# A change to a kernel

A Trainium2 kernel in raw Bass. Each change is traced through the code before it is run; then its result is given, and at the end why.

## The inputs

From the reference program:

~~~python
kernel_name = 'mk_seq_preln_d2_jaxref_r8_9fd5c4'
~~~

The reference program's inputs, by name, type and shape:

~~~text
L0_attn_hidden_states: float32 [1, 1024, 256]
L0_attn_w_qkv: float32 [256, 8192]
L0_attn_w_z: float32 [256, 4096]
L0_attn_w_b: float32 [256, 32]
L0_attn_w_a: float32 [256, 32]
L0_attn_conv_w: float32 [8192, 4]
L0_attn_dt_bias: float32 [32]
L0_attn_A_log: float32 [32]
L0_attn_norm_gamma: float32 [128]
L0_attn_w_out: float32 [4096, 256]
L0_ffn_W1: float32 [512, 256]
L0_ffn_b1: float32 [512]
L0_ffn_W2: float32 [512, 512]
L0_ffn_b2: float32 [512]
L0_ffn_W3: float32 [256, 512]
L0_ffn_b3: float32 [256]
L1_attn_Wq: float32 [256, 256]
L1_attn_bq: float32 [256]
L1_attn_Wk: float32 [256, 256]
L1_attn_bk: float32 [256]
L1_attn_Wv: float32 [256, 256]
L1_attn_bv: float32 [256]
L1_attn_Wo: float32 [256, 256]
L1_attn_bo: float32 [256]
L1_ffn_w_norm: float32 [256]
L1_ffn_w_router: float32 [256, 32]
L1_ffn_w_gate: float32 [32, 256, 176]
L1_ffn_w_up: float32 [32, 256, 176]
L1_ffn_w_down: float32 [32, 176, 256]
L1_ffn_sw_gate: float32 [256, 704]
L1_ffn_sw_up: float32 [256, 704]
L1_ffn_sw_down: float32 [704, 256]
L1_ffn_w_shared_gate: float32 [256, 1]
~~~

## The kernel

This version passes the check below. Parts that the changes do not touch are left out, as marked.

~~~python
from contextlib import ExitStack
import concourse.bass as bass
from concourse import mybir
ALU = mybir.AluOpType
ACT = mybir.ActivationFunctionType
AX_X = mybir.AxisListType.X
F32 = mybir.dt.float32
U32 = mybir.dt.uint32
P = 128
T = 1024
D = 256
KD = D // P
# ... lines 13 to 28 left out
    def sem(self, name, stage=None):
# ... lines 30 to 40 left out
def bc_mid(ap, n):
    p, m = ap.shape
    return ap.unsqueeze(1).to_broadcast([p, n, m])
# ... lines 44 to 46 left out
def layernorm_transposed(nc, a, x, hT, ident, eps, prefetch=None, rms_weight=None, weight_ready=None, xn=None, x_loaded=(), ident_loaded=None):
# ... lines 48 to 61 left out
    with nc.Block() as block:
# ... lines 63 to 67 left out
        def _(dve):
# ... lines 69 to 80 left out
            for t in range(NT):
                dve.tensor_scalar(ln[:, t], x[:, t], mv[:, t, 0:1], rstd[:, t:t + 1], ALU.subtract, ALU.mult).then_inc(s_ln, 1)
            if rms:
                dve.tensor_tensor(rstd2[:], rstd[:], rstd[:], ALU.mult).then_inc(s_rstd, 1)
                dve.wait_ge(s_rstd, 2)
                dve.tensor_tensor(rstd2[:], rstd2[:], mv[:, :, 1], ALU.mult).then_inc(s_rstd, 1)
# ... lines 87 to 94 left out
                for t in range(NT):
                    dve.scalar_tensor_tensor(xn[:, t], ln[:, t], rstd2[:, t:t + 1], rms_weight[:], ALU.mult, ALU.mult).then_inc(s_xn, 1)
# ... lines 97 to 106 left out
        def _(act):
            act.wait_ge(s_spread, 1)
            act.activation(root[:], spread[:], ACT.Sqrt).then_inc(s_root, 1)
            if rms:
                act.wait_ge(s_spread, 2)
                act.activation(root[:], spread[:], ACT.Sqrt).then_inc(s_root, 1)
# ... lines 113 to 123 left out
HK = 16
HD = 2
C = NT
IT = C * HD
BLK = 32
# ... lines 129 to 132 left out
STEPS = range(HK + 2)
INVERT = range(0, HK)
AHEAD = range(0, HK - 1)
SCAN = range(1, HK + 1)
FINISH = range(2, HK + 2)
class Uses:
    def __init__(self, sem, names, steps, before=0):
        self.sem, self.names = sem, names if callable(names) else (lambda h: names)
# ... lines 141 to 145 left out
    def base(self, h):
        return self.start[h]
    def done(self, h, name):
        return self.start[h] + list(self.names(h)).index(name) + 1
    def end(self, h):
        return self.start[h + 1]
# ... lines 152 to 155 left out
PLAN = [
    [("z0", 0)],
    [("p0", None)],
    [("norm_q", 0), ("p1", None)],
    [("z1", 3)],
    [("k0", 1), ("k1", 2)],
    [("v0", 1), ("v1", 2), ("v2", 3)],
    [("decay0", 3), ("decay1", 0), ("decay2", 1), ("decay3", 2), ("p2", None)],
    [("attn0", 1), ("p3", None)],
    [("flip0", 0)],
    [("kk0", 1), ("kk1", 3), ("v3", 2)],
    [("y6a", 3), ("y6b", 0), ("z2", 2), ("p4", None)],
    [],
    [("u6a", 3), ("u6b", 0)],
    [("p5", None)],
    [("y7_0", 0)],
    [("z3", 1)],
    [("flip1", 2), ("attn1", 3), ("p6", None)],
    [("p7", None), ("flip2", 1)],
    [("y7_1", 2), ("u7_0", 0)],
    [("flip3", 3)],
    [("out0", 1)],
    [("out1", 3), ("u7_1", 2)],
# ... lines 179 to 187 stand in the diff
    if name.startswith("flip") or name.startswith("out"):
        return h in FINISH
# ... lines 190 to 199 stand in the diff
        first = {"w_in": a.sb("w_in", [P, KD, 4 * P]), "w_ba": a.sb("w_ba", [P, KD, 64]), "conv_w": a.sb("conv_w", [P, HK, 4, 4]),
                 "dt_bias": a.sb("dt_bias", [P, 32]), "A_log": a.sb("A_log", [P, 32]), "gamma": a.sb("gamma", [P, 1]),
                 "own_row": a.sb("own_row", [P, BLK // 2, BLK])}
        loaded = {n: a.sem(f"{n}_loaded") for n in list(first) + CONSTS}
        x_loaded = [a.sem(f"x{i}_loaded") for i in range(4)]
# ... lines 205 to 225 left out
def heads(nc, outer, a, x, hT, consts, d, first, loaded):
# ... lines 227 to 232 left out
    S = a.sb("S", [P, HD, P])
# ... lines 234 to 240 left out
    k_norm, q_norm = a.sb("k_norm", [P, C]), a.sb("q_norm", [P, C])
    q_rows = a.sb("q_rows", [P, C, BLK])
    k_root = a.sb("k_root", [P, C])
# ... lines 244 to 250 left out
    kneg = [a.sb(f"kneg{i}", [P, C, P]) for i in range(2)]
    A0 = a.sb("A0", [P, BLK, BLK])
# ... lines 253 to 257 left out
    cb = a.sb("cb", [P, BLK])
# ... lines 259 to 277 left out
    def parts(ap, sizes):
        ap, at, out = ap.rearrange("p a b -> p (a b)"), 0, []
# ... lines 280 to 284 left out
    tot, diff, beta_by_e, beta_t, cum_t, ones, neg_rate = parts(z[:], [HK * IT, HK * IT, HK * IT, 2 * P, 4 * P, P, 32])
# ... lines 286 to 288 left out
    beta_t = beta_t.rearrange("p (half t) -> p half t", half=2)
# ... lines 290 to 293 left out
    s_beta, s_turned, s_bt = a.sem("beta_regrouped"), a.sem("beta_turned"), a.sem("beta_turned_copied")
# ... lines 295 to 302 left out
    bank = [a.psum([P, 4, P]) for i in range(4)]
    bank_a = a.psum([P, 4, P])
    bank_b = a.psum([P, 4, P])
    pair = a.psum([P, T])
    first_pairs = [pair, a.psum_banks[:, 0:2].rearrange("p a b -> p (a b)"), a.psum_banks[:, 2:4].rearrange("p a b -> p (a b)"),
                   a.psum_banks[:, 4:6].rearrange("p a b -> p (a b)")]
    def per_head(sem, *names, before=0, steps=INVERT):
        return Uses(a.sem(sem), names, steps, before)
    full = [Uses(a.sem(f"bank{b}_full"), lambda h, b=b: bank_plan(h, b), STEPS) for b in range(4)]
    free = [Uses(a.sem(f"bank{b}_free"), lambda h, b=b: bank_plan(h, b), STEPS) for b in range(4)]
    a_names = ["tx0", "su0"] + [f"{n}{c}" for c in range(1, C) for n in ("ks", "tx", "su")][:-1]
    b_names = ["o0"] + [f"{n}{c}" for c in range(1, C) for n in ("qs", "o")]
    a_full, a_free = per_head("scan_a_full", *a_names, steps=SCAN), per_head("scan_a_free", *a_names, steps=SCAN)
    b_full, b_free = per_head("scan_b_full", *b_names, steps=SCAN), per_head("scan_b_free", *b_names, steps=SCAN)
    dt_ready = per_head("dt_ready", *[f"dt{c}" for c in range(C - 1)], steps=SCAN)
    og_ready = per_head("og_ready", *[f"og{c}" for c in range(C)], steps=SCAN)
    sq_ready = per_head("squares_summed", *[f"sq{c}{e}" for c in range(C) for e in range(HD)], steps=SCAN)
    pair_full = per_head("pair_full", "0", "1", "2", "3", before=4, steps=AHEAD)
    pair_base = per_head("pair_base_written", "0", "1", "2", "3", before=4, steps=AHEAD)
    conv_done = per_head("conv_tap_done", *[f"{j}{t}" for j in range(4) for t in range(3)], before=12, steps=AHEAD)
    w_in_ready = per_head("w_in_loaded", "w", steps=AHEAD)
    w_z_ready = per_head("w_z_loaded", "w", steps=SCAN)
    w_o_ready = per_head("w_o_loaded", "w", steps=FINISH)
    k_ready = per_head("keys_ready", "k", before=1, steps=AHEAD)
    act_ready = per_head("silu_ready", "q", "sq", "v0", "v1")
    k_norm_ready = per_head("key_norm_ready", "0", "1", "2", "3")
    k_root_ready = per_head("key_root_ready", "it")
    q_norm_ready = per_head("query_norm_ready", "it")
    q_root_ready = per_head("query_root_ready", "it")
    s_rows = [a.sem(f"gate_rows{i}_loaded") for i in range(2)]
    s_ones, s_limit = a.sem("rows_of_ones"), a.sem("limit_written")
    dm_ready = per_head("decay_masked", "0", "1", "2", "3")
    kd_stored = per_head("kk_blocks_stored", "0", "1", "2", "3")
    blk_loaded = per_head("kk_blocks_loaded", "0", "1", "2", "3")
    cb_step = per_head("block_scale_step", "nd", "rnd", "cb", "turned")
# ... lines 338 to 344 stand in the diff
    normed = Uses(a.sem("outputs_normalised"), ["0", "1", "2", "3"], FINISH)
    tail_pow = per_head("tail_pow", "it", steps=FINISH)
    s_const = a.sem("constants_ready")
    s_first_kk, s_first_kneg = (a.sem(n) for n in ("first_kk", "first_kneg"))
    def flat(ap):
        return ap.rearrange("p a b -> p (a b)")
    def wait(eng, use, value, times=1):
        if value > 0:
            eng.wait_ge(use.sem, value * times)
    with nc.Block() as block:
        @block.sync
        def _(sp):
            def weights(name, use, h, tile):
                sp.dma_start(tile[:], d[name][h]).then_inc(use.sem, 16)
            def store_key_blocks(h):
                wait(sp, blk_loaded, blk_loaded.base(h), 16)
                for b in range(NB):
# ... lines 362 to 368 stand in the diff
                                 kd.rearrange("c b i j -> (c b) (i j)")).then_inc(blk_loaded.sem, 16)
            def gate_rows(h):
                for sign, rows in enumerate([row_to, row_from]):
                    src = cum_rows[sign, IT * h:IT * (h + 1)].rearrange("(g s) t -> g s t", g=4)
                    sp.dma_start(rows[h % 2][sign:P:32], src).then_inc(s_rows[h % 2], 16)
            sp.wait_ge(s_bt, 1)
            sp.dma_start(beta_dram.rearrange("(half p) t -> p half t", p=P), beta_t).then_inc(s_bstore, 16)
            sp.wait_ge(s_first_kneg, 2)
            store_key_blocks(0)
            sp.wait_ge(s_bstore, 16)
            by_block = beta_dram.rearrange("(h e c) (b i) -> e (c b) h i", e=HD, c=C, i=BLK)
            for e in range(HD):
                for s in range(2):
                    p0 = 64 * s + 32 * e
                    sp.dma_start(beta_rows[p0:p0 + 32], by_block[e]).then_inc(s_bload, 16)
            load_key_blocks(0)
# ... lines 385 to 390 left out
            weights("w_o", w_o_ready, 0, w_o)
            sp.wait_ge(s_ones, 4)
            sp.wait_ge(s_cstore, 32)
            sp.wait_ge(loaded["before"], 16)
# ... lines 395 to 400 stand in the diff
                    sp.wait_ge(solve_step.sem, solve_step.end(h))
# ... lines 402 to 415 stand in the diff
                    weights("w_z", w_z_ready, h, w_z)
                if h + 2 < HK:
                    sp.wait_ge(full[BANK["decay3"]].sem, full[BANK["decay3"]].done(h, "decay3"))
                    gate_rows(h + 2)
                    sp.wait_ge(pair_full.sem, pair_full.done(h, "3"))
                    weights("w_in", w_in_ready, h + 2, w_in)
                if h in FINISH and h <= HK:
                    sp.wait_ge(full[BANK["out3"]].sem, full[BANK["out3"]].done(h, "out3"))
                    weights("w_o", w_o_ready, h - 1, w_o)
        @block.tensor
        def _(pe):
# ... lines 427 to 433 left out
            def key_products(out, u, keys):
                for j in range(4):
                    kc = keys[:, (4 * u + j) * P:(4 * u + j + 1) * P]
                    ins = pe.matmul(out[:, j], kc, kc, start=True, stop=True)
                return ins
            def norms(out, squares):
                tokens = squares[:].rearrange("p (c b i) -> p b c i", b=NB, i=BLK)
                for b in range(NB):
                    ins = pe.matmul(out[BLK * b:BLK * (b + 1), 0:C * BLK], ones_col[:], tokens[:, b], start=True, stop=True)
                return ins
            def last_y7(b, j, c, par):
                return pe.matmul(bank[b][64:128, j], kneg[par][0:64, c, 64:128], Xh[0:64, c:IT:C], start=True, stop=True)
            def last_u7(b, u, i, par):
                e, c = i // 4, 4 * u + i % 4
                return pe.matmul(flat(bank[b][:])[0:64, i * 64:(i + 1) * 64], Y7[64:128, c * HD + e], Uf[par][64:128, e * C + c, 64:128],
                                 start=True, stop=True)
            def scan_quantum(h, c, part):
                old, cs = (h - 1) % 2, slice(c * P, (c + 1) * P)
                if part == 0:
                    pe.wait_ge(a_free.sem, a_free.ahead(h, f"ks{c}"))
                    pe.matmul(flat(bank_a[:, 0:2]), kT[(h - 1) % 3][:, cs], flat(S[:]), start=True, stop=True).then_inc(a_full.sem, 1)
                    pe.wait_ge(b_free.sem, b_free.ahead(h, f"qs{c}"))
                    pe.matmul(flat(bank_b[:, 0:2]), qT[old][:, cs], flat(S[:]), start=True, stop=True).then_inc(b_full.sem, 1)
                elif part == 1:
                    if c % 4 == 0:
                        pe.wait_ge(uf_ready.sem, uf_ready.base(h) - 1 + c // 4)
                    wait(pe, a_free, a_free.ahead(h, f"tx{c}"))
# ... lines 461 to 464 left out
                else:
                    pe.wait_ge(a_free.sem, a_free.done(h, f"tx{c}"))
                    wait(pe, b_free, b_free.ahead(h, f"o{c}"))
                    for e in range(HD):
                        ins = pe.matmul(bank_b[:, e], At[old][:, c * HD + e], Dl[:, e], start=True, stop=True)
                    ins.then_inc(b_full.sem, 1)
                    if c < C - 1:
                        pe.wait_ge(dt_ready.sem, dt_ready.done(h, f"dt{c}"))
                        pe.matmul(flat(bank_a[:, 0:2]), k_tok[old][:, c], flat(Dt[:]), start=True, stop=True).then_inc(a_full.sem, 1)
            def product(h, name):
                u = int(name[-1]) if name[-1].isdigit() else 0
                par = h % 2
# ... lines 477 to 487 stand in the diff
                    pe.wait_ge(k_ready.sem, k_ready.base(h) - 1)
                elif name == "kk0":
                    pe.wait_ge(k_ready.sem, k_ready.done(h, "k"))
                elif name == "norm_q":
                    pe.wait_ge(act_ready.sem, act_ready.done(h, "sq"))
                elif name == "v0":
                    pe.wait_ge(act_ready.sem, act_ready.done(h, "v1"))
                elif name == "decay0":
                    pe.wait_ge(s_rows[par], 32 * (h // 2 + 1))
                    for g in range(1, 4):
                        more = free[BANK[f"decay{g}"]]
                        wait(pe, more, more.ahead(h, f"decay{g}"))
                elif name.startswith("flip"):
                    pe.wait_ge(normed.sem, normed.done(h, str(u)))
                elif name == "out0":
                    pe.wait_ge(w_o_ready.sem, w_o_ready.done(h, "w") * 16)
# ... lines 504 to 515 stand in the diff
                    pe.wait_ge(free[BANK["y7_0"]].sem, free[BANK["y7_0"]].done(h, "y7_0"))
                elif name == "u7_1":
                    pe.wait_ge(free[BANK["y7_1"]].sem, free[BANK["y7_1"]].done(h, "y7_1"))
                if name not in ("y6b", "u6b", "u7_0", "decay1", "decay2", "decay3"):
                    wait(pe, free[b], free[b].ahead(h, name))
                if name.startswith("z"):
                    for j in range(2):
                        c = 2 * u + j
                        for k in range(KD):
                            ins = pe.matmul(flat(bank[b][:, 2 * j:2 * j + 2]), hT[:, k, c * P:(c + 1) * P], w_z[:, k],
# ... lines 526 to 529 left out
                elif name == "decay0":
                    for s in range(4):
                        for g in range(4):
                            r, out = slice(32 * g, 32 * g + 2), bank[BANK[f"decay{g}"]]
                            ins = pe.matmul(out[:, s], row_from[par][r, s], row_to[par][r, s], start=True, stop=True)
                            if s == 3:
                                ins.then_inc(full[BANK[f"decay{g}"]].sem, 1)
                elif name.startswith("norm"):
                    norms(flat(bank[b][:]), y[1]).then_inc(full[b].sem, 1)
# ... lines 539 to 563 left out
                elif name == "y6a":
                    ba, bb = BANK["y6a"], BANK["y6b"]
                    for c in range(C):
                        at = slice(c * 64, (c + 1) * 64)
# ... lines 568 to 571 left out
                elif name == "u6a":
                    ba, bb = BANK["u6a"], BANK["u6b"]
                    first, second = flat(bank[ba][:]), flat(bank[bb][:])
                    for i in range(IT):
                        at, mine = slice(32 * i, 32 * i + 32), (i % C) * HD + i // C
# ... lines 577 to 603 left out
            acc = flat(bank_a[:]).rearrange("p (c n) -> p c n", c=C)
# ... lines 605 to 610 left out
            for u in range(2):
                key_products(pair[:, 512 * u:512 * u + 512].rearrange("p (a b) -> p a b", b=P), u, kT[0]).then_inc(s_first_kk, 1)
            pe.wait_ge(s_beta, 1)
            rows = beta_by_e.rearrange("p h e c -> p (h e c)")
            for half in range(2):
                ins = pe.transpose(bank_b[:, half], rows[:, half * P:(half + 1) * P], ident[:])
            ins.then_inc(s_turned, 1)
# ... lines 618 to 620 left out
            pe.matmul(flat(bank_a[:, 0:2]), upto[:], q(G_), start=True, stop=True).then_inc(s_cum, 1)
            pe.matmul(flat(bank_a[:, 2:4]), ones, q(G_), start=True, stop=True).then_inc(s_cum, 1)
            pe.wait_ge(s_v, 11)
            for half in range(2):
                ins = pe.transpose(bank_b[:, 2 + half], diff[:, half * P:(half + 1) * P], ident[:])
            ins.then_inc(s_cturned, 1)
# ... lines 627 to 633 stand in the diff
                    if h in SCAN:
                        scan_quantum(h, *QUANTA[k])
                    for name in row_of(h, k):
                        product(h, name)
        @block.scalar
        def _(act):
            def conv_base(j, head, out, fulls):
                act.wait_ge(pair_full.sem, fulls)
                act.activation(y[j][:], out, ACT.Copy, scale=conv_w[:, head, j, 3:4]).then_inc(pair_base.sem, 1)
            def keys(h, taps):
                act.wait_ge(conv_done.sem, taps)
                act.activation(kT[h % 3][:], y[0][:], ACT.Silu).then_inc(k_ready.sem, 1)
            def key_norms(h):
                act.wait_ge(cb_step.sem, cb_step.done(h, "turned"))
                wait(act, k_root_ready, k_root_ready.base(h))
                for b in range(NB):
                    r = slice(BLK * b, BLK * (b + 1))
                    act.activation(k_norm[r], nd_t[r, b:BLK:NB], ACT.Copy).then_inc(k_norm_ready.sem, 1)
            def scan_quantum(h, c, part):
                if part == 0:
                    act.wait_ge(b_full.sem, b_full.done(h, f"qs{c}"))
                    for e in range(HD):
                        i = c * HD + e
                        ins = act.activation(O1[:, e], bank_b[:, e], ACT.Copy, scale=coef[:, GAM, h - 1, i:i + 1])
# ... lines 658 to 667 left out
            def squares(h, c):
# ... lines 669 to 671 left out
                for e in range(HD):
                    wait(act, sq_ready, sq_ready.ahead(h, f"sq{c}{e}"))
                    act.activation(junk[:], og[(h - 1) % 2][:, c * HD + e], ACT.Square,
                                   accum_out=ms[:, c * HD + e:c * HD + e + 1]).then_inc(sq_ready.sem, 1)
            def evacuate(h, name):
                par, b = h % 2, BANK[name]
                u = int(name[-1]) if name[-1].isdigit() else 0
                if name.startswith("decay"):
                    act.wait_ge(free[b].sem, free[b].done(h, name))
# ... lines 681 to 683 left out
                if name.startswith("p"):
                    if u % 2:
                        j = u // 2
                        if j == 1:
                            act.wait_ge(full[BANK["norm_q"]].sem, full[BANK["norm_q"]].done(h, "norm_q"))
                        elif j >= 2:
                            act.wait_ge(full[BANK["v3"]].sem, full[BANK["v3"]].done(h, "v3"))
# ... lines 691 to 695 left out
                if name.startswith("z"):
                    if u == 0:
                        wait(act, og_ready, og_ready.base(h))
                    act.activation(z[:, 2 * u:2 * u + 2].rearrange("p a b -> p (a b)"), flat(bank[b][:]), ACT.Silu).then_inc(free[b].sem, 1)
                elif name.startswith("kk"):
                    act.activation(flat(kneg[1 - par][:, 4 * u:4 * u + 4]), flat(bank[b][:]), ACT.Copy, scale=-1.0).then_inc(free[b].sem, 1)
                elif name.startswith("flip"):
                    act.activation(flat(ogT[:, 4 * u:4 * u + 4]), flat(bank[b][:]), ACT.Copy, scale=gamma[:]).then_inc(free[b].sem, 1)
                elif name == "y6a":
                    act.activation(flat(Y6[32:64]), flat(bank[b][:])[32:64], ACT.Copy).then_inc(free[b].sem, 1)
                elif name == "y6b":
                    act.activation(flat(Y6[96:128]), flat(bank[b][:])[96:128], ACT.Copy).then_inc(free[b].sem, 1)
                elif name == "u6a":
                    mine = flat(bank[b][:]).rearrange("p (i n) -> p i n", n=BLK)
                    act.activation(Xh[32:64, :, 0:32], mine[32:64], ACT.Copy).then_inc(x10_ready.sem, 1)
                    act.activation(Uf[par][0:32, :, 32:64], mine[0:32], ACT.Copy).then_inc(free[b].sem, 1)
                elif name == "u6b":
                    mine = flat(bank[b][:]).rearrange("p (i n) -> p i n", n=BLK)
                    act.activation(Uf[par][64:96, :, 96:128], mine[64:96], ACT.Copy).then_inc(free[b].sem, 1)
                elif name.startswith("y7"):
                    act.activation(flat(Y7[64:128, 8 * u:8 * u + 8]), flat(bank[b][:])[64:128], ACT.Copy).then_inc(free[b].sem, 1)
                elif name.startswith("u7"):
                    mine = flat(bank[b][:]).rearrange("p (e c n) -> p e c n", e=HD, n=HALF)
                    dst = Uf[par][:].rearrange("p (e c) i -> p e c i", e=HD)
                    act.activation(dst[0:64, :, 4 * u:4 * u + 4, 64:128], mine[0:64], ACT.Copy).then_inc(free[b].sem, 1)
            def activations(h, k):
                if h in INVERT:
                    conv = conv_done.base(h)
                    if k == 0:
                        act.wait_ge(conv_done.sem, conv - 6)
                        wait(act, b_full, b_full.base(h))
                        act.activation(qT[h % 2][:], y[1][:], ACT.Silu).then_inc(act_ready.sem, 1)
                    elif k == 1:
                        act.wait_ge(act_ready.sem, act_ready.done(h, "q"))
                        act.activation(y[1][:], qT[h % 2][:], ACT.Square).then_inc(act_ready.sem, 1)
                    elif k in (2, 3):
# ... lines 732 to 741 stand in the diff
            act.wait_ge(loaded["conv_w"], 16)
            conv_base(0, 0, first_pairs[0], 1)
            keys(0, 3)
            act.wait_ge(s_v, 2)
# ... lines 746 to 757 stand in the diff
            act.activation(q(GAMC), tot, ACT.Exp).then_inc(s_a, 1)
            conv_base(3, 0, first_pairs[3], 4)
# ... lines 760 to 765 stand in the diff
                for k in range(NQUANTA):
                    if h in SCAN:
                        scan_quantum(h, *QUANTA[k])
                    for name in row_of(h, k):
                        evacuate(h, name)
# ... lines 771 to 774 left out
        def _(dve):
            def conv_tap(j, t, head, src, bases, before):
# ... lines 777 to 779 left out
                else:
                    dve.wait_ge(conv_done.sem, before)
                dve.scalar_tensor_tensor(y[j][:, shift:T], src[:, 0:T - shift], conv_w[:, head, j, t:t + 1], y[j][:, shift:T],
                                         ALU.mult, ALU.add).then_inc(conv_done.sem, 1)
            def scan_quantum(h, c, part):
                old, it = (h - 1) % 2, c * HD
                if part == 0:
                    dve.wait_ge(a_full.sem, a_full.done(h, f"ks{c}"))
                    for e in range(HD):
                        ins = dve.scalar_tensor_tensor(X[:, e], bank_a[:, e], coef[:, NGAM, h - 1, it + e:it + e + 1],
                                                       v_s[old][:, it + e], ALU.mult, ALU.add)
# ... lines 791 to 794 left out
                else:
# ... lines 796 to 798 left out
                    elif c < C - 1:
                        dve.wait_ge(a_full.sem, a_full.done(h, f"su{c}"))
                        for e in range(HD):
                            ins = dve.scalar_tensor_tensor(S[:, e], S[:, e], coef[:, GAMC, h - 1, it + e:it + e + 1],
                                                           bank_a[:, e], ALU.mult, ALU.add)
                        ins.then_inc(a_free.sem, 1)
                    if c % 2 == 0:
                        b = BANK[f"z{c // 2}"]
                        dve.wait_ge(free[b].sem, free[b].done(h, f"z{c // 2}"))
# ... lines 808 to 810 left out
                    if c == 0:
                        for k in range(4):
                            b = BANK[f"flip{k}"]
                            if h - 1 in FINISH:
                                dve.wait_ge(full[b].sem, full[b].done(h - 1, f"flip{k}"))
                        dve.tensor_copy(mine, bank_b[:, 0:2]).then_inc(b_free.sem, 1)
                    else:
                        dve.tensor_tensor(mine, bank_b[:, 0:2], O1[:], ALU.add).then_inc(b_free.sem, 1)
                    dve.wait_ge(b_free.sem, b_free.done(h, f"o{c}"))
                    dve.tensor_tensor(mine, mine, gate, ALU.mult).then_inc(og_ready.sem, 1)
            def block_scales(h):
                dve.wait_ge(blk_loaded.sem, blk_loaded.end(h) * 16)
                wait(dve, solve_step, solve_step.base(h))
                diag = flat(A0[:])[:, 0:BLK * BLK:BLK + 1]
                dve.tensor_scalar(nd[:], diag, -1.0, EPS, ALU.mult, ALU.add).then_inc(cb_step.sem, 1)
                dve.wait_ge(cb_step.sem, cb_step.done(h, "nd"))
                dve.reciprocal(rnd[:], nd[:]).then_inc(cb_step.sem, 1)
                dve.wait_ge(cb_step.sem, cb_step.done(h, "rnd"))
                dve.tensor_tensor(cb[:], rnd[:], beta_rows[:, h], ALU.mult).then_inc(cb_step.sem, 1)
                wait(dve, k_norm_ready, k_norm_ready.base(h))
# ... lines 831 to 837 stand in the diff
            def decay_inverse(h, u):
                b = BANK[f"u7_{u}"]
                dve.wait_ge(free[b].sem, free[b].done(h, f"u7_{u}"))
                part = Uf[h % 2][:].rearrange("p (e c) i -> p e c i", e=HD)[:, :, 4 * u:4 * u + 4]
                mine = Dm[:].rearrange("p (c e) i -> p e c i", e=HD)[:, :, 4 * u:4 * u + 4]
                dve.tensor_tensor(part, part, mine, ALU.mult).then_inc(uf_ready.sem, 1)
            def norm_factors(h):
                dve.wait_ge(tail_pow.sem, tail_pow.done(h, "it"))
                dve.tensor_tensor(fac[:].rearrange("p (c e) -> p c e", e=HD), rs[:].rearrange("p (c e) -> p c e", e=HD),
                                  bc_last(rqs[:], HD), ALU.mult).then_inc(tail_dve.sem, 1)
            def evacuate(h, name):
                par, b = h % 2, BANK[name]
                u = int(name[-1]) if name[-1].isdigit() else 0
                if name in ("k0", "k1"):
                    dve.wait_ge(full[b].sem, full[b].done(h, name))
                    dve.tensor_copy(flat(k_tok[par][:, 4 * u:4 * u + 4]), flat(bank[b][:])).then_inc(free[b].sem, 1)
                elif name == "norm_q":
                    dve.wait_ge(full[b].sem, full[b].done(h, name))
                    dve.transpose(flat(q_rows[:]), flat(bank[b][:])[:, 0:C * BLK]).then_inc(free[b].sem, 1)
                    dve.wait_ge(free[b].sem, free[b].done(h, name))
                    wait(dve, q_root_ready, q_root_ready.base(h))
                    dve.tensor_scalar(q_norm[:], q_rows[:, :, 0], EPS, None, ALU.add).then_inc(q_norm_ready.sem, 1)
                elif name.startswith("v"):
                    if u == 0:
                        dve.wait_ge(k_root_ready.sem, k_root_ready.end(h))
                    dve.wait_ge(full[b].sem, full[b].done(h, name))
                    dve.tensor_tensor(v_s[par][:, 4 * u:4 * u + 4].rearrange("p (c e) i -> p c (e i)", e=HD),
                                      bank[b][:].rearrange("p (c e) i -> p c (e i)", e=HD),
                                      bc_last(k_root[:, 2 * u:2 * u + 2], HD * P), ALU.mult).then_inc(free[b].sem, 1)
                elif name.startswith("out"):
                    dve.wait_ge(full[b].sem, full[b].done(h, name))
                    xs = flat(x[:, 2 * u:2 * u + 2])
                    dve.tensor_tensor(xs, xs, flat(bank[b][:]), ALU.add).then_inc(free[b].sem, 1)
                elif name.startswith("decay"):
                    dve.wait_ge(full[b].sem, full[b].done(h, name))
                    dve.tensor_tensor(Dm[:, 4 * u:4 * u + 4], bank[b][:], bc_mid(limit[:], 4), ALU.min).then_inc(free[b].sem, 1)
                elif name.startswith("attn"):
# ... lines 875 to 879 left out
                    ins.then_inc(free[b].sem, 1)
            def variance(h):
                dve.wait_ge(q_root_ready.sem, q_root_ready.done(h - 2, "it"))
                dve.tensor_scalar(rqs[:], q_root[h % 2][:], float(P) ** -0.5, None, ALU.mult).then_inc(tail_dve.sem, 1)
                dve.wait_ge(tail_dve.sem, tail_dve.done(h, "rqs"))
                dve.tensor_tensor(rq2[:], rqs[:], rqs[:], ALU.mult).then_inc(tail_dve.sem, 1)
                dve.wait_ge(tail_dve.sem, tail_dve.done(h, "rq2"))
                dve.wait_ge(sq_ready.sem, sq_ready.end(h - 1))
                dve.tensor_tensor(var[:].rearrange("p (c e) -> p c e", e=HD), ms[:].rearrange("p (c e) -> p c e", e=HD),
                                  bc_last(rq2[:], HD), ALU.mult).then_inc(tail_dve.sem, 1)
                dve.wait_ge(tail_dve.sem, tail_dve.done(h, "var0"))
                dve.tensor_scalar(var[:], var[:], 1.0 / P, EPS, ALU.mult, ALU.add).then_inc(tail_dve.sem, 1)
# ... lines 892 to 898 left out
            dve.tensor_copy(ba, flat(bank_a[:]).rearrange("p (c n) -> p c n", c=C)).then_inc(s_v, 1)
            dve.wait_ge(loaded["dt_bias"], 16)
            dve.wait_ge(s_v, 2)
            dve.tensor_tensor(y_g, ba[:, :, 32:64], bc_mid(first["dt_bias"][:], C), ALU.add).then_inc(s_v, 1)
            dve.wait_ge(s_v, 3)
            dve.scalar_tensor_tensor(ay, y_g, -1.0, y_g, ALU.mult, ALU.max).then_inc(s_v, 1)
            dve.wait_ge(s_a, 2)
            dve.tensor_scalar(e_b, e_b, 1.0, None, ALU.add).then_inc(s_v, 1)
            dve.wait_ge(s_v, 5)
            dve.reciprocal(q4(BETA), by_head(e_b)).then_inc(s_v, 1)
            dve.wait_ge(s_v, 6)
# ... lines 910 to 923 stand in the diff
            dve.wait_ge(s_cturned, 1)
            dve.tensor_copy(cum_t[:, 0], bank_b[:, 2:4]).then_inc(s_ct, 1)
            dve.tensor_scalar(cum_t[:, 1], bank_b[:, 2:4], -1.0, None, ALU.mult).then_inc(s_ct, 1)
# ... lines 927 to 932 stand in the diff
            first_convolution(2)
            first_convolution(3)
            dve.wait_ge(s_limit, 1)
            dve.wait_ge(s_a, 7)
            dve.wait_ge(s_v, 13)
            for h in STEPS:
                for k in range(NQUANTA):
                    if h in SCAN:
                        scan_quantum(h, *QUANTA[k])
                    if h in FINISH:
                        if k == AT["variance"]:
# ... lines 944 to 960 stand in the diff
        @block.gpsimd
        def _(pool):
            def normalize(h, u):
                if u == 0:
                    pool.wait_ge(tail_dve.sem, tail_dve.done(h, "fac"))
                mine = og[h % 2][:, 4 * u:4 * u + 4]
                pool.tensor_tensor(mine, mine, bc_last(fac[:, 4 * u:4 * u + 4], P), ALU.mult).then_inc(normed.sem, 1)
            def key_root(h):
                pool.wait_ge(k_norm_ready.sem, k_norm_ready.end(h))
# ... lines 970 to 977 stand in the diff
                    n, m = j // 2 + 1, BLK - 1 - j
                    pool.wait_ge(solve_step.sem, solve_step.ahead(h, f"m{j}"))
                    pool.tensor_tensor(tmp[:, 0:n, 0:m], bc_last(XT[:, 0:n, j], m), bc_mid(A0[:, j, j + 1:BLK], n),
                                       ALU.mult).then_inc(solve_step.sem, 1)
                    pool.wait_ge(solve_step.sem, solve_step.done(h, f"m{j}"))
                    pool.tensor_tensor(XT[:, 0:n, j + 1:BLK], XT[:, 0:n, j + 1:BLK], tmp[:, 0:n, 0:m], ALU.add).then_inc(solve_step.sem, 1)
# ... lines 984 to 994 left out
            pool.tensor_scalar(limit[:], upto[:], 1e30, -1e30, ALU.mult, ALU.add).then_inc(s_limit, 1)
# ... lines 996 to 998 left out
            for h in STEPS:
                if h in INVERT:
# ... lines 1001 to 1007 left out
                if h in AHEAD:
                    b = BANK["u6a"]
                    pool.wait_ge(full[b].sem, full[b].done(h, "u6a"))
# ... lines 1011 to 1013 left out
def perceptron(nc, x, hT, consts, d, load_experts):
    with ExitStack() as stack:
# ... lines 1016 to 1032 left out
        bank = [a.psum([P, 512]) for i in range(4)]
# ... lines 1034 to 1036 left out
        with nc.Block() as block:
# ... lines 1038 to 1070 left out
            def _(dve):
                dve.wait_ge(loaded["b3"], 16)
                dve.tensor_tensor(x[:], x[:], bc_mid(b3[:], NT), ALU.add).then_inc(s_bias, 1)
# ... lines 1074 to 1082 left out
def attention(nc, x, hT, consts, d, buf, sums, s_zeroed, s_sums):
    ident = consts["ident"]
    with ExitStack() as stack:
# ... lines 1086 to 1117 left out
        inverse = [a.sb(f"inverse{i}", [P, 2 * P]) for i in range(2)]
# ... lines 1119 to 1121 left out
        bank = [score[0][:, 0:512], score[1][:, 0:512], flip[0][:].rearrange("p a b -> p (a b)"), mix[0][:]]
# ... lines 1123 to 1125 left out
        with nc.Block() as block:
# ... lines 1127 to 1149 left out
            def _(act):
                act.wait_ge(loaded["bqk"], 16)
                act.wait_ge(s_bias, 1)
                for n, (w, f, half) in enumerate(qk_units):
                    act.wait_ge(s_full, n + 1)
                    bias = tiles["bqk"][:, 1, f:f + 1] if w else bq_half[:, f:f + 1]
                    act.activation(qkT[w][:, f, half * 512:(half + 1) * 512], bank[n % 4], ACT.Identity, bias=bias,
                                   scale=1.0 if w else -0.5).then_inc(s_qk, 1)
            @block.vector
            def _(dve):
                dve.wait_ge(loaded["bqk"], 16)
                dve.tensor_scalar(bq_half[:], tiles["bqk"][:, 0], -0.5, None, ALU.mult).then_inc(s_bias, 1)
                dve.wait_ge(loaded["bo"], 16)
                dve.tensor_tensor(x[:], x[:], bc_mid(tiles["bo"][:], NT), ALU.add).then_inc(s_bo, 1)
                dve.wait_ge(loaded["bv"], 16)
                for u in range(NT // 2):
                    dve.wait_ge(s_full, 8 + u + 1)
                    dve.tensor_tensor(v[:, 2 * u:2 * u + 2], bank[u].rearrange("p (a b) -> p a b", a=2),
                                      bc_mid(tiles["bv"][:], 2), ALU.add).then_inc(s_v, 1)
# ... lines 1169 to 1179 left out
        with nc.Block() as block:
# ... lines 1181 to 1256 left out
            def _(act):
# ... lines 1258 to 1265 left out
                def first_half(p, s):
# ... lines 1267 to 1270 left out
                    act.activation(probT[b % 2][s][:, 0:4, (p % 2) * P:(p % 2 + 1) * P], flip[0][:], ACT.Copy).then_inc(s_pt[0], 1)
                def rows_out(b):
                    act.wait_ge(s_rows, b + 1)
                    act.activation(inverse[b % 2][:], mix[1 - b % 2][:, 2 * P:4 * P], ACT.Copy).then_inc(s_rowsw, 1)
# ... lines 1275 to 1284 left out
            def _(dve):
# ... lines 1286 to 1296 left out
                def feats_out(b):
# ... lines 1298 to 1300 left out
                    dve.tensor_tensor(featsT[:, f, t * P:(t + 2) * P], mix[b % 2][:, 0:2 * P], inverse[b % 2][:],
                                      ALU.mult).then_inc(s_ftw, 1)
# ... lines 1303 to 1359 left out
def route_and_share(nc, a, x, hT, consts, rows, w_r, iota, token, loaded, sw_gu, sw_down, buf, s_zeroed):
    N = NT * TOPK
    before_, ones = consts["before"], a.sb("ones", [P, P])
# ... lines 1363 to 1375 left out
    row = a.sb("row", [P, N])
# ... lines 1377 to 1390 left out
    with nc.Block() as block:
# ... lines 1392 to 1431 left out
        def _(act):
            act.wait_ge(s_tops, 2 * NT + 1)
            act.activation(gate[:], lg[:, :, E], ACT.Exp, scale=-1.0).then_inc(s_e, 1)
# ... lines 1435 to 1443 left out
        def _(dve):
            def hidden(n):
# ... lines 1446 to 1449 left out
                dve.tensor_tensor(hsh[0:fn, f, half * 512:(half + 1) * 512], up[0:fn, n % 2], upp[n % 2][0:fn, :],
                                  ALU.mult).then_inc(s_hsh, 1)
# ... lines 1452 to 1464 left out
            dve.tensor_tensor(hot[:].rearrange("p t s e -> p (t s) e"), bc_last(idxf[:].rearrange("p t s -> p (t s)"), E),
                              bc_mid(iota[:], N), ALU.is_equal).then_inc(s_r, 1)
# ... lines 1467 to 1478 left out
            dve.tensor_tensor(rows[:, :, D:D + E], shift[:], bc_last(rsum[:], E), ALU.mult).then_inc(s_r, 1)
            dve.wait_ge(s_pos, 1)
            dve.tensor_tensor(prod[:], hot[:], pos_ps[:, :, 0:E].unsqueeze(2).to_broadcast([P, NT, TOPK, E]), ALU.mult).then_inc(s_r, 1)
# ... lines 1482 to 1486 left out
            dve.scalar_tensor_tensor(row[:], idxf[:].rearrange("p t s -> p (t s)"), float(CAP), pos[:], ALU.mult, ALU.add).then_inc(s_r, 1)
            dve.wait_ge(s_r, 14)
            dve.scalar_tensor_tensor(dest_f[:], valid[:], -SKIP, row[:], ALU.mult, ALU.add).then_inc(s_r, 1)
# ... lines 1490 to 1495 left out
            for u in range(NT // 2):
                dve.wait_ge(s_down, u + 1)
                for j in range(2):
                    t = 2 * u + j
                    dve.scalar_tensor_tensor(x[:, t], down[u % 2][:, j], gate[:, t:t + 1], x[:, t], ALU.mult, ALU.add).then_inc(s_add, 1)
# ... lines 1501 to 1515 left out
def experts(nc, a, x, consts, d, w_gu, gu_loaded, spare, spare_loaded, buf, sums, s_sums, out):
# ... lines 1517 to 1533 left out
    s_tb, s_bt, s_gb, s_sg, s_hh = (a.sem(n) for n in ("rows_flipped", "rowsT_written", "hidden_ready", "silu_written", "hidden_written"))
# ... lines 1535 to 1539 left out
    with nc.Block() as block:
# ... lines 1541 to 1584 left out
        def _(pe):
            def flip(e):
                pe.wait_ge(s_be[e % UB], 16 * (e // UB + 1))
                if e >= 2:
                    pe.wait_ge(s_bt, e - 1)
# ... lines 1590 to 1592 left out
            def hidden(e):
                pe.wait_ge(s_bt, e + 1)
# ... lines 1595 to 1629 left out
        def _(dve):
            def rows_out(e):
# ... lines 1632 to 1634 left out
                dve.tensor_copy(bT[e % UN][:], tb[e % 2][:, 0:KD]).then_inc(s_bt, 1)
            def hidden(e):
# ... lines 1637 to 1639 left out
                dve.tensor_tensor(hh[e % UN][:], sg[e % UN][:], gb[e % 2][:, FE:2 * FE], ALU.mult).then_inc(s_hh, 1)
            def places(e):
# ... lines 1642 to 1644 left out
                dve.tensor_scalar(empty[e % UN][:], number, 0.0, spare[:, 0:1], ALU.is_equal, ALU.mult).then_inc(s_empty, 1)
                dve.wait_ge(s_empty, e + 1)
                dve.scalar_tensor_tensor(place[e % UN][:], number, float(T), empty[e % UN][:], ALU.add, ALU.add).then_inc(s_place, 1)
            def y_out(e):
                dve.wait_ge(s_yb, e + 1)
                dve.tensor_scalar(ys[e % UN][:], yb[e % 2][:, 0:D], be[e % UB][:, D + e:D + e + 1], None, ALU.mult).then_inc(s_ys, 1)
# ... lines 1651 to 1670 left out
        def _(act):
# ... lines 1672 to 1676 left out
            def hT_out(e):
# ... lines 1678 to 1680 left out
                act.activation(hhT[e % UN][:], ht[e % 2][0:FH, 0:2], ACT.Copy).then_inc(s_hht, 1)
# ... lines 1682 to 1725 left out
def layouts(inp):
# ... lines 1727 to 1745 left out
    get = lambda n: np.asarray(inp[n])
# ... lines 1747 to 1778 left out
~~~

## The check

Each version is built for the chip and then run in the instruction-level simulator with its race detector on. The run must end, and the outputs must be finite and agree with the reference within bounds. A version can fail by a data race, a semaphore race, a deadlock, NaN or inf, wrong values, a read of memory that it has not written, or a refusal by the build. The simulator fills memory that was never written with NaN and refuses most reads of bytes that still belong to an earlier tile.

## Change 1, to the kernel above

~~~diff
--- before.py
+++ after.py
@@ -179,9 +179,15 @@
     [("out2", 0), ("out3", 1)],
 ]
 BANK = {name: b for row in PLAN for name, b in row}
+FIRST = [[(name, BANK[name]) for name in row.split()] for row in (
+    "k0", "p0 p1", "norm_q k1", "p2 p3", "v0 v1", "v2 kk0", "kk1 v3", "p4 p5", "decay0 decay1 decay2 decay3", "attn0",
+    "attn1", "p6 p7", "", "", "", "y6a y6b", "u6a u6b", "y7_0", "y7_1 u7_0", "u7_1", "", "", "")]
 TAPS = {3: [(0, 0), (0, 1)], 4: [(0, 2)], 8: [(1, 0)], 9: [(1, 1), (1, 2)], 14: [(2, 0)], 15: [(2, 1), (2, 2)], 18: [(3, 0)], 20: [(3, 1)], 21: [(3, 2)]}
 AT = {"variance": 0, "factors": 7, "turn": 9, "scales": 12, "keys": 3, "norms": 12}
+FIRST_TAPS = {1: [(0, 0), (0, 1), (0, 2)], 4: [(1, 0), (1, 1), (1, 2)], 9: [(2, 0), (2, 1), (2, 2)], 12: [(3, 0), (3, 1), (3, 2)]}
+FIRST_AT = {"turn": 14, "scales": 13, "keys": 2, "norms": 13}
 INVERSE = [19, 21]
+FIRST_INVERSE = [18, 19]
 def belongs(h, name):
     if name.startswith("z"):
         return h in SCAN
@@ -190,10 +196,14 @@
     if name.startswith("kk") or name.startswith("p"):
         return h in AHEAD
     return h in INVERT
+def plan(h):
+    return PLAN if h else FIRST
 def bank_plan(h, bank):
-    return [name for row in PLAN for name, b in row if b == bank and belongs(h, name)]
+    return [name for row in plan(h) for name, b in row if b == bank and belongs(h, name)]
 def row_of(h, k):
-    return [name for name, b in PLAN[k] if belongs(h, name)]
+    return [name for name, b in plan(h)[k] if belongs(h, name)]
+def at(h, what):
+    return (FIRST_AT if h == 0 else AT).get(what)
 def gated_delta(nc, x, hT, consts, d):
     with ExitStack() as stack:
         a = Alloc(nc, stack, "gdn")
@@ -338,7 +348,7 @@
     solve_step = per_head("solve_step", "scale", "init", *[f"{o}{j}" for j in range(BLK - 1) for o in "ma"])
     xd_stored = per_head("inverse_blocks_stored", "0", "1")
     u_loaded = per_head("inverse_blocks_loaded", "0", "1", "2", "3")
-    xh_ready = per_head("inverse_blocks_turned", "0", "1", "2")
+    xh_ready = per_head("inverse_blocks_turned", "0", "2", "1")
     x10_ready = per_head("x10_written", "it")
     uf_ready = per_head("inverse_decayed", "0", "1")
     tail_dve = Uses(a.sem("tail_vector"), ["rqs", "rq2", "var0", "var", "fac"], FINISH)
@@ -362,7 +372,8 @@
                     r = slice(BLK * b, BLK * (b + 1))
                     sp.dma_start(kd[:, b].rearrange("c i j -> i c j"), kneg[h % 2][r, :, r]).then_inc(kd_stored.sem, 16)
             def load_key_blocks(h):
-                wait(sp, xd_stored, xd_stored.base(h), 16)
+                if h > 1:
+                    sp.wait_ge(xd_stored.sem, xd_stored.base(h) * 16)
                 sp.wait_ge(kd_stored.sem, kd_stored.end(h) * 16)
                 for g in range(4):
                     sp.dma_start(A0[32 * g:32 * g + 32].rearrange("p i j -> p (i j)"),
@@ -395,6 +406,11 @@
             gate_rows(0)
             gate_rows(1)
             sp.wait_ge(s_const, 1)
+            def key_block_stores(h):
+                for name in ("kk0", "kk1"):
+                    sp.wait_ge(free[BANK[name]].sem, free[BANK[name]].done(h, name))
+                store_key_blocks(h + 1)
+            key_block_stores(0)
             for h in STEPS:
                 if h in INVERT:
                     wait(sp, a_full, a_full.base(h))
@@ -402,14 +418,14 @@
                     wait(sp, u_loaded, u_loaded.base(h), 16)
                     for s in range(2):
                         sp.dma_start(xd[:, :, :, s].rearrange("k b n i -> (k b) n i"), XT[64 * s:64 * s + 64]).then_inc(xd_stored.sem, 16)
+                    if h == 0:
+                        load_key_blocks(1)
                     sp.wait_ge(xd_stored.sem, xd_stored.end(h) * 16)
                     for b in range(NB):
                         r = slice(BLK * b, BLK * (b + 1))
                         sp.dma_start(Uf[h % 2][r, :, r], xd[:, b].rearrange("k n s i -> (n s) k i")).then_inc(u_loaded.sem, 16)
-                if h in AHEAD:
-                    for name in ("kk0", "kk1"):
-                        sp.wait_ge(free[BANK[name]].sem, free[BANK[name]].done(h, name))
-                    store_key_blocks(h + 1)
+                if h in AHEAD and h:
+                    key_block_stores(h)
                     load_key_blocks(h + 1)
                 if h in SCAN and h < HK:
                     sp.wait_ge(full[BANK["z3"]].sem, full[BANK["z3"]].done(h, "z3"))
@@ -477,11 +493,17 @@
                 if name.startswith("p"):
                     if u == 0:
                         pe.wait_ge(w_in_ready.sem, w_in_ready.done(h, "w") * 16)
-                    if u % 2 == 0:
+                    if h == 0 and u == 0:
+                        pe.wait_ge(conv_done.sem, 3)
+                    elif u % 2 == 0:
                         pe.wait_ge(conv_done.sem, conv_done.ahead(h, f"{u // 2}0"))
                     project(u, pair)
                     return
                 b = BANK[name]
+                if h == 0 and name == "k0":
+                    pe.wait_ge(conv_done.sem, 6)
+                elif h == 0 and name in ("norm_q", "k1"):
+                    pe.wait_ge(conv_done.sem, 9)
                 if name == "z0":
                     pe.wait_ge(w_z_ready.sem, w_z_ready.done(h, "w") * 16)
                 elif name == "k0":
@@ -504,12 +526,13 @@
                     for k in range(4):
                         pe.wait_ge(free[BANK[f"flip{k}"]].sem, free[BANK[f"flip{k}"]].done(h, f"flip{k}"))
                 elif name == "y6a":
-                    pe.wait_ge(xh_ready.sem, xh_ready.end(h))
+                    pe.wait_ge(xh_ready.sem, xh_ready.done(h, "2"))
                     pe.wait_ge(free[BANK["y6b"]].sem, free[BANK["y6b"]].ahead(h, "y6b"))
                 elif name == "u6a":
                     pe.wait_ge(free[BANK["u6b"]].sem, free[BANK["u6b"]].ahead(h, "u6b"))
                 elif name == "y7_0":
                     pe.wait_ge(x10_ready.sem, x10_ready.done(h, "it"))
+                    pe.wait_ge(xh_ready.sem, xh_ready.end(h))
                 elif name == "y7_1":
                     pe.wait_ge(free[BANK["u6b"]].sem, free[BANK["u6b"]].done(h, "u6b"))
                     wait(pe, free[BANK["u7_0"]], free[BANK["u7_0"]].ahead(h, "u7_0"))
@@ -627,7 +650,6 @@
             pe.wait_ge(s_ct, 2)
             first_projection(3)
             pe.wait_ge(s_const, 1)
-            pe.wait_ge(conv_done.sem, 12)
             pe.wait_ge(s_first_kneg, 2)
             for h in STEPS:
                 for k in range(NQUANTA):
@@ -732,10 +754,10 @@
                         act.wait_ge(conv_done.sem, conv - 3 * (3 - k))
                         act.activation(y[k][:], y[k][:], ACT.Silu).then_inc(act_ready.sem, 1)
                 if h in AHEAD:
-                    if k == AT["keys"]:
+                    if k == at(h, "keys"):
                         wait(act, a_full, a_full.base(h))
                         keys(h + 1, conv_done.done(h, "02"))
-                    if k == AT["norms"]:
+                    if k == at(h, "norms"):
                         key_norms(h + 1)
             act.wait_ge(loaded["A_log"], 16)
             act.activation(neg_rate, first["A_log"][:], ACT.Exp).then_inc(s_a, 1)
@@ -746,12 +768,12 @@
             act.activation(e_b, ba[:, :, 0:32], ACT.Exp, scale=-1.0).then_inc(s_a, 1)
             act.wait_ge(s_v, 4)
             act.activation(l1, ay, ACT.Exp, scale=-1.0).then_inc(s_a, 1)
+            for u in range(2):
+                act.wait_ge(s_first_kk, u + 1)
+                act.activation(flat(kneg[0][:, 4 * u:4 * u + 4]), pair[:, 512 * u:512 * u + 512], ACT.Copy, scale=-1.0).then_inc(s_first_kneg, 1)
             act.wait_ge(s_v, 7)
             act.activation(ay, l1, ACT.Ln).then_inc(s_a, 1)
             conv_base(1, 0, first_pairs[1], 2)
-            for u in range(2):
-                act.wait_ge(s_first_kk, u + 1)
-                act.activation(flat(kneg[0][:, 4 * u:4 * u + 4]), pair[:, 512 * u:512 * u + 512], ACT.Copy, scale=-1.0).then_inc(s_first_kneg, 1)
             conv_base(2, 0, first_pairs[2], 3)
             act.wait_ge(s_v, 11)
             act.activation(q(GAM), diff, ACT.Exp).then_inc(s_a, 1)
@@ -760,6 +782,8 @@
             act.wait_ge(s_v, 13)
             act.activation(q(TAIL), tot, ACT.Exp).then_inc(s_a, 1)
             key_norms(0)
+            act.wait_ge(k_norm_ready.sem, k_norm_ready.end(0))
+            act.activation(k_root[:], k_norm[:], ACT.Sqrt).then_inc(k_root_ready.sem, 1)
             act.wait_ge(loaded["gamma"], 16)
             act.wait_ge(s_a, 7)
             for h in STEPS:
@@ -831,7 +855,7 @@
                 dve.transpose(nd_t[:], nd[:]).then_inc(cb_step.sem, 1)
             def turn_blocks(h):
                 dve.wait_ge(u_loaded.sem, u_loaded.end(h) * 16)
-                for b in range(3):
+                for b in (0, 2, 1):
                     r = slice(BLK * b, BLK * (b + 1))
                     dst = Xh[r, :, 32:64] if b == 1 else Xh[r, :, 0:32]
                     dve.transpose(dst, Uf[h % 2][r, :, r]).then_inc(xh_ready.sem, 1)
@@ -910,14 +934,14 @@
             dve.tensor_copy(beta_by_e, q4(BETA).rearrange("p h c e -> p h e c")).then_inc(s_beta, 1)
             dve.wait_ge(s_a, 3)
             dve.tensor_scalar(l1, l1, 1.0, None, ALU.add).then_inc(s_v, 1)
+            dve.wait_ge(s_turned, 1)
+            dve.tensor_copy(beta_t, bank_b[:, 0:2]).then_inc(s_bt, 1)
             dve.wait_ge(s_a, 4)
             dve.scalar_tensor_tensor(soft, y_g, 0.0, ay, ALU.max, ALU.add).then_inc(s_v, 1)
             dve.wait_ge(s_v, 8)
             dve.scalar_tensor_tensor(g_c, soft, -1.0, bc_mid(neg_rate, C), ALU.mult, ALU.mult).then_inc(s_v, 1)
             dve.wait_ge(s_v, 9)
             dve.tensor_copy(q4(G_), by_head(g_c)).then_inc(s_v, 1)
-            dve.wait_ge(s_turned, 1)
-            dve.tensor_copy(beta_t, bank_b[:, 0:2]).then_inc(s_bt, 1)
             dve.wait_ge(s_cum, 2)
             dve.tensor_copy(tot, flat(bank_a[:, 2:4]))
             dve.tensor_copy(diff, flat(bank_a[:, 0:2])).then_inc(s_v, 1)
@@ -927,6 +951,7 @@
             first_convolution(1)
             dve.wait_ge(s_bload, 64)
             block_scales(0)
+            dve.tensor_tensor(A0[:], A0[:], bc_mid(cb[:], BLK), ALU.mult).then_inc(solve_step.sem, 1)
             dve.wait_ge(s_a, 6)
             dve.tensor_scalar(q(NGAM), q(GAM), -1.0, None, ALU.mult).then_inc(s_v, 1)
             dve.tensor_tensor(tot, tot, diff, ALU.subtract).then_inc(s_v, 1)
@@ -944,17 +969,18 @@
                             variance(h)
                         if k == AT["factors"]:
                             norm_factors(h)
-                    if k == AT["turn"] and h in INVERT:
+                    if h in INVERT and k == at(h, "turn"):
                         turn_blocks(h)
-                    if k == AT["scales"] and h in AHEAD:
+                    if h in AHEAD and k == at(h, "scales"):
                         block_scales(h + 1)
                     for name in row_of(h, k):
                         evacuate(h, name)
                     if h in AHEAD:
-                        for j, t in TAPS.get(k, ()):
+                        for j, t in (TAPS if h else FIRST_TAPS).get(k, ()):
                             conv_tap(j, t, h + 1, pair, pair_base.done(h, str(j)), conv_done.ahead(h, f"{j}{t}"))
-                    if k in INVERSE and h in INVERT:
-                        decay_inverse(h, INVERSE.index(k))
+                    inverse = INVERSE if h else FIRST_INVERSE
+                    if k in inverse and h in INVERT:
+                        decay_inverse(h, inverse.index(k))
             for u in range(4):
                 b = BANK[f"out{u}"]
                 dve.wait_ge(free[b].sem, free[b].done(HK + 1, f"out{u}"))
@@ -970,8 +996,9 @@
                 pool.tensor_tensor(k_root[:], k_norm[:], powers[:, 0:C], ALU.pow).then_inc(k_root_ready.sem, 1)
             def eliminate(h):
                 pool.wait_ge(cb_step.sem, cb_step.done(h, "cb"))
-                pool.tensor_tensor(A0[:], A0[:], bc_mid(cb[:], BLK), ALU.mult).then_inc(solve_step.sem, 1)
-                key_root(h)
+                if h:
+                    pool.tensor_tensor(A0[:], A0[:], bc_mid(cb[:], BLK), ALU.mult).then_inc(solve_step.sem, 1)
+                    key_root(h)
                 wait(pool, xd_stored, xd_stored.base(h), 16)
                 pool.tensor_tensor(XT[:], own_row[:], bc_mid(cb[:], BLK // 2), ALU.mult).then_inc(solve_step.sem, 1)
                 for j in range(BLK - 1):
~~~

### Trace

1. The diff in order.
- Adds `FIRST`, `FIRST_TAPS`, `FIRST_AT`, `FIRST_INVERSE`: a step-0 order of products over banks 0 to 3.
- `plan(h)`, `bank_plan`, `row_of`, `at`: the `full`/`free` counts now follow the step's plan.
- `xh_ready` names become "0","2","1"; `turn_blocks` loops over (0, 2, 1).
- SP: `load_key_blocks` waits on `xd_stored` only for h > 1. The stores for head 1 move before the loop, and the load of head 1 moves inside step 0.
- PE: `p0`, `k0`, `norm_q`, `k1` get waits on `conv_done` (3, 6, 9), and the wait for 12 before the loop goes. `y6a` waits for "2", `y7_0` for the end of `xh_ready`.
- ACT: the first `kneg` copies move up, and a Sqrt writes `k_root` before the loop.
- DVE: the `beta_t` copy moves up. The multiply `A0 *= cb` of head 0 now runs here, after `block_scales(0)`.
- Pool: the scale multiply and `key_root` run only for h > 0.

2. Row and bank counts. `FIRST` has 23 entries, rows 0 to 22, and `PLAN` has 23. At h = 0 bank 0 holds norm_q, decay1, y6b, u6b, y7_0, u7_0. Bank 1 holds k0, v0, kk0, decay2, attn0. Bank 2 holds k1, v1, v3, decay3, y7_1, u7_1. Bank 3 holds v2, kk1, decay0, attn1, y6a, u6a. Issue order on PE and the `done` indices both come from this list, so they agree.

3. Can PE overwrite a bank that the first convolutions still read? `first_pairs[1]` is banks 0 and 1, `[2]` is banks 2 and 3, `[3]` is banks 4 and 5, and `[0]` is `pair`. `k0` (bank 1) waits for 6, meaning taps of j = 0 and 1 are done. `norm_q` and `k1` (banks 0 and 2) wait for 9. `v2` (bank 3) is issued later. `p0` waits for 3, after `s_first_kneg` 2 has released `pair`. `bank_a` and `bank_b` are next written in the scan of step 1, behind `p2`, which needs more than 12. Each bank is covered.

4. Does step 0 lock up over the projections? Three taps of j = 0 run at DVE k = 1 and bring `conv_done` from 12 to 15; `p2` in row 3 needs the j = 0 taps. Taps at k = 4 give 18 for `p4` in row 7, taps at k = 9 give 21 for `p6` in row 11, and k = 12 gives 24. ACT writes each base in rows 1, 3, 7 and 11, ahead of the taps that need it. `keys(1, 15)` at ACT k = 2 follows DVE k = 1, and `kk0` comes in row 5. No cycle is found.

5. Does `conv_base` for head 1 overwrite a live `y`? For j = 1 it waits for full `norm_q`, issued one row before p3. For j = 2 and 3 it waits for full `v3`, in row 6, before p5 in row 7. All value transposes are issued by then, and the Trainium skill's TensorE page has matmuls complete in program order. That stays safe.

6. SP order. `key_block_stores(0)` waits for kk0 and kk1, which need nothing from SP beyond loads issued earlier. In step 0 SP waits for `solve_step.end(0)`, then stores XT, then loads A0 for head 1. Pool's last read of A0 is behind that wait, so dropping the `xd_stored` wait for h = 1 loses nothing. `block_scales(1)` at k = 13 waits for `blk_loaded.end(1)`, and that load is issued before SP waits on `u_loaded`. No deadlock.

7. The turned blocks. `y6a` waits for two transposes, blocks 0 and 2. The printed `last_y7` reads Xh rows 0:64, which include block 1, and `y7_0` waits for all three. The `y6a` operand lines are left out. The renaming is consistent with the loop order.

8. `k_root` on ACT: `k_norm` is written by four copies, then `act.wait_ge(k_norm_ready.sem, k_norm_ready.end(0))` precedes the Sqrt. The read of ACT's own writes is guarded. `v0` on DVE waits for `k_root_ready.end(0)` = 1, from this single increment.

9. Solve semaphore at h = 0: DVE adds "scale" and Pool adds "init", unordered. Does any wait ask for 1? The printed waits are `ahead(h, "m0")`, which needs 2 and hence both, and later values. No wait is met by one in place of the other, and Pool's read of the scaled A0 is ordered.

10. The moved multiply itself reads `A0` and `cb` on DVE. Who orders them? A0: `dve.wait_ge(blk_loaded.sem, blk_loaded.end(h) * 16)` is at the head of `block_scales`. For `cb` the sequence is: wait "nd"; `reciprocal(rnd)`; wait "rnd"; `dve.tensor_tensor(cb[:], rnd[:], beta_rows[:, h], ALU.mult).then_inc(cb_step.sem, 1)`; `wait(dve, k_norm_ready, k_norm_ready.base(h))`; `dve.transpose(nd_t[:], nd[:])`; end of function. At h = 0 `k_norm_ready.base(0)` is 0, so that helper emits nothing. Then comes `dve.tensor_tensor(A0[:], A0[:], bc_mid(cb[:], BLK), ALU.mult)`.
So between the write of `cb` and its read there is no wait for `cb_step` = 3, only a transpose.

11. Is queue order enough? The Trainium skill's VectorE page says that the drain does not make a same-engine read-after-write safe and that a semaphore is the ordering to have. It also reports that one intervening DVE op removed the stale read in its measurement, so values may come out right. That is no semaphore order, though. This kernel waits on its own increments before such reads in these places, among others: "nd" and "rnd" here, `b_free.done` after the og write, "rqs" and "rq2" in `variance`, and the new ACT wait in step 8. Before the change Pool read `cb` behind `pool.wait_ge(cb_step.sem, cb_step.done(h, "cb"))`. That wait still guards Pool but does nothing for DVE.

12. Remaining moves. The `beta_t` copy waits for `s_turned`, fed by `s_beta` just before it. The earlier `kneg` copies wait on `s_first_kk`, from products issued before PE's `s_beta` wait. Neither closes a loop.

13. Weighing: plan, banks, SP order and counts hold. The one open access is the DVE read of `cb` in the head-0 multiply, unordered on every schedule with the DVE write two instructions earlier. A race detector that asks for semaphore order should report it before any value is compared; the forecast is a data race on `cb`. The remaining doubt is whether the detector accepts the intervening transpose.

Verdict before the run: it fails with a data race (chance of passing: 17 in 100).

### Result

The version failed with a data race.

~~~text
RaceCondition: Single-core race (core 0)
READ(heads_cb) without proper synchronization with prior op WRITE(heads_cb) which is DVE instruction #55, but this READ is only synchronized with DVE instructions through #54.
Prior Instruction I-9266 : DVE TensorTensor wait:S[heads_block_scale_step]>=2 out=[dt.float32@heads_cb_set:[[32, 128], [1, 32]]] in=[dt.float32@heads_rnd_set:[[32, 128], [1, 32]], dt.float32@heads_beta_rows_set:[[512, 128], [1, 32]]] op=AluOpType.mult  update:S[heads_block_scale_step]++1
Current Instruction I-9268 : DVE TensorTensor out=[dt.float32@heads_A0_set:[[1024, 128], [1, 1024]]] in=[dt.float32@heads_A0_set:[[1024, 128], [1, 1024]], dt.float32@heads_cb_set:[[32, 128], [0, 32], [1, 32]]] op=AluOpType.mult  update:S[heads_solve_step]++1
~~~

## Trying a fix

Step 10 found this fault. I-9266 is the `cb` product, waiting `heads_block_scale_step` >= 2; I-9268 is the head-0 multiply of `A0`, with no wait. DVE #55 is therefore uncovered. The repair needs a DVE wait for 3 between them; the left neighbour `block_scales` serves later heads without this read.

~~~diff
--- before.py
+++ after.py
@@ -952,4 +952,5 @@
             dve.wait_ge(s_bload, 64)
             block_scales(0)
+            dve.wait_ge(cb_step.sem, cb_step.done(0, "cb"))
             dve.tensor_tensor(A0[:], A0[:], bc_mid(cb[:], BLK), ALU.mult).then_inc(solve_step.sem, 1)
             dve.wait_ge(s_a, 6)
~~~

`done(0, "cb")` is 3, the count that the write of `cb` itself completes, so the multiply is ordered behind it. The increment for "turned" comes later on the same engine and is safe to leave uncounted. The producer is already issued, so no deadlock arises. The remaining risk is a second fault hidden by this early stop: the reordered step 0, the split wait before `y6a`, or left-out lines in Pool's and PE's work. Chance of passing: 80 in 100.

The patched version passed the check.

The run confirms that the named access was the fault in the check; the patched version was not run on a chip. The wait cures it by ordering the read behind the completed write of `cb`, and all of the change is kept. It gives up only the freedom of head 0's multiply to start before that write completes. The same wait at the end of `block_scales` would also serve, but would repeat for every later head.

## Why change 1 failed

The rule, from the message and the Trainium skill's VectorE page, is that on VectorE a same-engine read after a write needs a wait or an explicit drain, since queue order and the DRAIN after every DVE op do not supply it. In the passing kernel Pool did this multiply behind `pool.wait_ge(cb_step.sem, cb_step.done(h, "cb"))`.

Harm on a chip is not settled (not run). The same page reports that one intervening DVE op removed the stale read in its measurements, and the transpose is such an op. That is a measured result; the check asks for semaphore order.

The trace in hindsight. Step 10 decided it, and step 11 gave the rule and rightly noted the intervening transpose. Both hold.

The result settles step 13's doubt: the detector does not accept the transpose as ordering. The patched version differs from the failing one by one wait, so its pass bears out the conclusions of steps 3 to 9 and 12 for the check only.

The `ahead` values in steps 3, 4 and 9 rest on a definition that is left out. Step 5's "all value transposes" also rests partly on left-out lines.

To carry over. When an instruction moves to the engine that produces its operand, check whether the wait that guarded it on the old engine came along. Evaluate helper waits such as `wait(...)` at the first index, where they may emit nothing.
